# A change to a kernel

A Trainium2 kernel in raw Bass for eight cores. Each change is traced through the code before it is run; then its result is given, and at the end why.

## The inputs

From the reference program:

~~~python
kernel_name = 'mk_adaln_d1_jaxref_r8_8dbf39'
~~~

The reference program's inputs, by name, type and shape, before any split over the cores:

~~~text
L0_attn_x: float32 [8, 512, 128]
L0_attn_in_proj_w: float32 [256, 128]
L0_attn_in_proj_b: float32 [256]
L0_attn_conv_w: float32 [128, 1, 4]
L0_attn_conv_b: float32 [128]
L0_attn_A_log: float32 [128, 32]
L0_attn_B_w: float32 [32, 128]
L0_attn_B_b: float32 [32]
L0_attn_C_w: float32 [32, 128]
L0_attn_C_b: float32 [32]
L0_attn_dt_w: float32 [128, 128]
L0_attn_dt_b: float32 [128]
L0_attn_out_w: float32 [128, 128]
L0_attn_out_b: float32 [128]
L0_attn_ln_g: float32 [128]
L0_attn_ln_beta: float32 [128]
L0_ffn_Wg: float32 [128, 16]
L0_ffn_W1: float32 [16, 128, 256]
L0_ffn_b1: float32 [16, 256]
L0_ffn_W11: float32 [16, 128, 256]
L0_ffn_b11: float32 [16, 256]
L0_ffn_W2: float32 [16, 256, 128]
L0_ffn_b2: float32 [16, 128]
L0_ffn_Ws1: float32 [128, 512]
L0_ffn_bs1: float32 [512]
L0_ffn_Ws11: float32 [128, 512]
L0_ffn_bs11: float32 [512]
L0_ffn_Ws2: float32 [512, 128]
L0_ffn_bs2: float32 [128]
L0_c: float32 [8, 128]
L0_wmod: float32 [128, 768]
~~~

## The kernel

This version passes the check below. Parts that the changes do not touch are left out, as marked.

~~~python
from contextlib import ExitStack
import numpy as np
import concourse.bass as bass
from concourse import mybir
F32 = mybir.dt.float32
F32R = mybir.dt.float32r
ALU = mybir.AluOpType
ACT = mybir.ActivationFunctionType
AX = mybir.AxisListType
CORES = 8
T, D, N = 512, 128, 32
E, H, HS = 16, 256, 512
P = 128
TT = T // P
NB = 2
TB = T // NB
BT = TB // P
CHUNK = 64
KC = TB // CHUNK
DL = P // N
# ... lines 21 to 23 left out
SHARED = HS // H
NE = SHARED + E
MH = H // P
WE = 2 * H + MH * D + 2 * MH
# ... lines 28 to 31 left out
CONST = dict(ct=P, cols=16, ident=P, win=2 * D, wdt=D, wb=P, wc=P, alog_d=N, restart=TB, wout=D, wg=E,
             lng=D, lnb=D, order=E, ysel=2 * N - DL, sel=N, alog_t=TILES)
IN_B, CONV_W, CONV_B, B_B, C_B, DT_B, OUT_B, BS2 = 0, 2, 6, 7, 8, 9, 10, 11
SIZES = [6, 7, 7, 6, 6]
FIRST = [sum(SIZES[:i]) for i in range(len(SIZES))]
NG = len(SIZES)
GM = max(SIZES)
STEPS = NB * NG
NU = STEPS * KC
HALF = NU // NB
SEG = 2 * CHUNK + 1
BRING = CRING = 3
IRING = 2
SRING = 4
# ... lines 46 to 53 stand in the diff
    def __init__(self, eng, sem):
        self.eng, self.sem, self.n = eng, sem, 0
    def __call__(self, ins):
        ins.then_inc(self.sem, 1)
        self.n += 1
    def wait(self, but=0):
        self.eng.wait_ge(self.sem, self.n - but)
def schedule():
    def share(n, k):
        return range(-(-n * k // KC), -(-n * (k + 1) // KC))
    def sums(u):
        step, k = divmod(u, KC)
        out = []
        if k == 0 and step and step % NG == 0:
            out += [("ysum_last", u - 1)]
        elif k and step % NG == NG - 1:
            out += [("ysum_part", u - 1)]
# ... lines 71 to 77 stand in the diff
        if u < HALF:
            out += [("d", u), ("seed", u)]
        else:
            if x is not None:
                out += [("hid", x)] + [("h11", x + 1)] * (x + 1 < NE)
            out += [("seed", u)]
# ... lines 84 to 100 stand in the diff
        if k == 0:
            out += [("load_b", step + BRING - 1)] * (BRING <= step + BRING - 1 < STEPS)
        if k == KC - 1:
            out += [("load_c", step + CRING - 1)] * (CRING <= step + CRING - 1 < STEPS)
        if step + 1 < STEPS:
            n = SIZES[(step + 1) % NG]
            out += [("inv", (step + 1, j)) for j in (share(n, k) if step else range(n * max(k - 1, 0) // (KC - 1), n * k // (KC - 1)))]
        out += [("scan", u)]
        if u == 2:
            out += [("prod", 1)]
        if k == KC - 1 and u < HALF:
# ... lines 112 to 131 stand in the diff
            beside = beside + [("load_w", w)]
            w += 1
# ... lines 134 to 141 stand in the diff
        weights = [("load_w", w)] if w < NE else []
        w += len(weights)
        if v < len(first):
            items += unit(u, weights + first[v][0], None, first[v][1], [("norm2", 0)] * (v == 2))
        else:
            beside = list(weights)
# ... lines 148 to 164 stand in the diff
        if j == 3:
# ... lines 166 to 175 stand in the diff
    with ExitStack() as ctx:
        def sb(name, cols, dt=F32, parts=P):
            return ctx.enter_context(nc.sbuf_tensor(name, [parts, cols], dt))
        def bank(name, n=1):
            return ctx.enter_context(nc.psum_tensor(name, [P, 512 * n], F32))
# ... lines 181 to 193 left out
        wmod_sb, b2_sb = sb("wmod_sb", 6 * D), sb("b2_sb", D, F32, E)
        Wall = sb("WE", NE * WE)
        W = [Wall[:, k * WE:(k + 1) * WE] for k in range(NE)]
# ... lines 197 to 202 left out
        SA, CA, SB, CB, SAB = (mc[:, i:i + 1] for i in range(5))
        gab, sgn, mag = sb("gab", 2 * D), sb("sgn", 2 * D), sb("mag", 2 * D)
# ... lines 205 to 207 left out
        Xn, hT, hbT = sb("Xn", T), sb("hT", T), sb("hbT", T)
        XC = sb("XC", T + KW - 1)
        XS, ZG = sb("XS", T), sb("ZG", T)
# ... lines 211 to 216 left out
        SC = sb("SC", N)
        DD = [sb(f"DD{i}", GM * SEG) for i in range(2)]
        yg = sb("yg", TB)
        om, X2n = sb("om", TB), sb("X2n", TB)
        h2T = [sb(f"h2T{b}", TB) for b in range(NB)]
# ... lines 222 to 229 stand in the diff
        y_order = sb("y_order", P)
        h2H, h2L = sb("h2H", TB, F32R), sb("h2L", TB, F32R)
        W1H, W1L = ([sb(f"{n}{e}", 2 * H, F32R) for e in range(DEDICATED)] for n in ("W1H", "W1L"))
        with ExitStack() as ring:
            def rows_of(name, count):
                return [ring.enter_context(nc.sbuf_tensor(f"{name}{i}", [P, GM * TB], F32)) for i in range(count)]
            Bt, Ct, IV = rows_of("Bt", BRING), rows_of("Ct", CRING), rows_of("IV", IRING)
# ... lines 237 to 239 left out
        EB = [bank(f"e_{i}", 2) for i in range(2)]
        YSA = bank("y_sum")
        F0 = bank("f0")
        F12 = bank("f12", 2)
        F = [F0, F12[:, 0:512], F12[:, 512:1024]]
# ... lines 245 to 248 left out
        B0_PS = F[1][:, 0:SIZES[0] * CHUNK]
        XC_PARTS = [slice(0, TB + 2 * KW), slice(TB + 2 * KW, T)]
        O_PS = [F[0], EB[0][:, 0:512]]
        H2_PS = [F[1], EB[1][:, 0:512]]
        LG_PS = [F[2], EB[0][:, 512:1024]]
# ... lines 254 to 259 stand in the diff
            return u - (3 if u < HALF else 2)
        def h1_bank(x):
            return F[x % 2][:, :]
        def h11_bank(x):
# ... lines 264 to 276 stand in the diff
        b_loaded = [sem(f"b_loaded{i}") for i in range(BRING)]
        w_loaded = [sem(f"w_loaded{e}") for e in range(NE)]
        c_loaded = [sem(f"c_loaded{i}") for i in range(CRING)]
        g_loaded = [sem(f"g_loaded{i}") for i in range(GRING)]
        bc_stored = [sem(f"bc_stored{i}") for i in range(NB)]
        def s(name):
            return sems[name]
        def blk(t, b):
            return t[:, b * TB:(b + 1) * TB]
        def tiles(ap, w=D):
            return ap.rearrange("p (j d) -> p j d", d=w)
        def where(u):
            step, k = divmod(u, KC)
            b, g = divmod(step, NG)
            return step, k, b, FIRST[g], SIZES[g]
        def inverses_before(step):
            return 2 * SIZES[0] + sum(SIZES[j % NG] for j in range(step))
        def segs(t, n):
            return t[:, 0:n * SEG].rearrange("p (n e) -> p n e", e=SEG)
# ... lines 296 to 303 stand in the diff
                         ).then_inc(g_loaded[n % GRING], 16)
        block = ctx.enter_context(nc.Block())
        @block.sync
        def _(sp):
            def consts_in(a, z, done):
                sp.dma_start(cs[:, a:z], consts[:, a:z]).then_inc(s(done), 16)
            sp.dma_start(X[:, :], x).then_inc(s("ld_x"), 16)
            consts_in(at["ident"][0], at["wdt"][0], "ld_id")
            sp.wait_ge(s("ld_x"), 16)
# ... lines 313 to 318 stand in the diff
                r0 = b * 2 * N + row0 + n0
                src = BCD[r0:r0 + n, :].rearrange("n t -> (n t)")
                return sp.dma_start(tile[:, 0:n * TB], src.unsqueeze(0).broadcast_to([P, n * TB]))
            def store_rows(b):
                sp.wait_ge(s("bc_ready"), b + 1)
                sp.dma_start(BCD[b * 2 * N:(b + 1) * 2 * N, :], blk(BC, b)).then_inc(bc_stored[b], 16)
                sp.wait_ge(bc_stored[b], 16)
            def load_w(k):
                sp.dma_start(W[k], wexp[k]).then_inc(w_loaded[k], 16)
# ... lines 328 to 334 stand in the diff
                if what == "load_b":
                    sp.wait_ge(s("d_done"), KC * (i - BRING + 1))
                    rows(i, 0, Bt[i % BRING]).then_inc(b_loaded[i % BRING], 16)
                elif what == "load_c":
                    sp.wait_ge(s("ysum_done"), i - CRING + 1)
                    rows(i, N, Ct[i % CRING]).then_inc(c_loaded[i % CRING], 16)
                elif what == "store_rows":
                    store_rows(i)
                elif what == "load_w":
                    load_w(i)
# ... lines 345 to 357 stand in the diff
                    sp.dma_start(blk(out, i), blk(X2, i)).then_inc(s("stored"), 16)
            sp.wait_ge(s("stored"), 16 * NB)
        @block.gpsimd
        def _(pool):
            gp = nc.gpsimd
            own = Chain(pool, s("pool_own"))
            gp.memset(mexp[:, :], -0.5).then_inc(s("mexp_set"), 1)
            gp.memset(XC[:, :], 0.0).then_inc(s("xc_set"), 1)
            for t in bcols:
                gp.memset(t[:, :], 0.0).then_inc(s("bcols_ready"), 1)
            for t in DD:
                gp.memset(t[:, :], 0.0).then_inc(s("d_set"), 1)
            pool.wait_ge(s("d_set"), 2)
            for t in DD:
                gp.memset(segs(t, GM)[:, :, 0:1], HUGE).then_inc(s("d_set"), 1)
            pool.wait_ge(s("mexp_set"), 1)
            def inv_std(n, w):
                pool.wait_ge(s("var_ready"), n + 1)
                gp.tensor_tensor(rstd[:, 0:w], ve[:, 0:w], mexp[:, 0:w], ALU.pow).then_inc(s("rstd_ready"), 1)
            inv_std(0, TT)
            pool.wait_ge(s("ld_id"), 16)
            gp.tensor_copy(y_order[:, :].rearrange("p (g u l) -> p g u l", g=G, l=DL),
                           cst("ident").rearrange("p (u g l) -> p g u l", g=G, l=DL)).then_inc(s("order_ready"), 1)
            gp.tensor_tensor(bsel[:, :], cst("ident")[:, 0:NBIAS], cst("ident")[:, LOW:KB], ALU.add
                             ).then_inc(s("bsel_ready"), 1)
            for what, i in items:
# ... lines 384 to 390 stand in the diff
                                     ).then_inc(s("ub_done"), 1)
                    if i == 14:
                        own.wait()
                        gp.tensor_tensor(tiles(XG[:, :]), tiles(X[:, :]), gbias[:, :].unsqueeze(1).broadcast_to([P, TT, D]),
                                         ALU.add).then_inc(s("xg_done"), 1)
# ... lines 396 to 402 stand in the diff
                    pool.wait_ge(s("gab_in"), 2)
                    pool.wait_ge(s("ld_c2"), 32)
                    own(gp.tensor_scalar(sgn[:, :], gab[:, :], 0.0, 2.0, ALU.is_ge, ALU.mult))
                    own(gp.tensor_scalar(mag[:, :], mag[:, :], 0.25, None, ALU.max))
                    own.wait()
                    own(gp.tensor_scalar(sgn[:, :], sgn[:, :], -1.0, None, ALU.add))
                    own.wait()
                    own(gp.tensor_tensor(gab[:, :], sgn[:, :], mag[:, :], ALU.mult))
                    own.wait()
# ... lines 412 to 420 left out
                elif what == "mid1":
                    inv_std(1 + 2 * i, BT)
                elif what == "mid2":
                    inv_std(2 + 2 * i, BT)
                elif what == "lo" and i < DEDICATED:
# ... lines 426 to 446 stand in the diff
            ident = cst("ident")
            pe.wait_ge(s("sct_ready"), 1)
            pe.wait_ge(s("ld_m1"), 16)
            for m in range(2):
                last = mm(MOD_PS[:, m:m + 1], wmod_sb[:, m * D:(m + 1) * D], sct[:, 0:1], start=True, stop=True)
            last.then_inc(s("mod_ps"), 1)
            pe.wait_ge(s("ld_id"), 16)
            for j in range(TT):
                pe.wait_ge(s("xn_ready"), j + 1)
                tr(HT_PS[:, j * P:(j + 1) * P], Xn[:, j * P:(j + 1) * P], ident).then_inc(s("hT_ps"), 1)
            for n, r in enumerate(XC_PARTS):
                pe.wait_ge(s("hT_ready"), n + 1)
                mm(XC_PS[n][:, r], cst("win")[:, 0:D], hT[:, r], start=True, stop=True).then_inc(s("inp_ps"), 1)
            mm(Z_PS[:, :], cst("win")[:, D:2 * D], hT[:, :], start=True, stop=True).then_inc(s("inp_ps"), 1)
            pe.wait_ge(s("ld_c1"), 16)
            def steps(b):
# ... lines 463 to 465 left out
                cols = blk(XS, b)
                mm(BC_PS[b][0:N, :], cst("wb")[:, 0:N], cols, start=True, stop=True)
                mm(BC_PS[b][N:2 * N, :], cst("wc")[:, 0:N], cols, start=True, stop=True).then_inc(s("bc_ps"), 1)
                mm(DT_PS[b], cst("wdt"), cols, start=True, stop=True).then_inc(s("dt_ps"), 1)
# ... lines 470 to 479 left out
            pe.wait_ge(s("ld_m2"), 16)
# ... lines 481 to 486 left out
            pe.wait_ge(s("order_ready"), 1)
# ... lines 488 to 493 left out
            def first_layer(dst, x, c0):
                b, e = divmod(x, NE)
                to = [dst[:, m * TB:(m + 1) * TB] for m in range(MH)]
                if b == 0:
# ... lines 498 to 512 stand in the diff
                       start=m == 0, stop=False, skip_group_check=True)
                for m in range(MH):
                    last = mm(to[m], W[e][:, part[m]], h2T[b][:, :], start=False, stop=m == MH - 1, skip_group_check=True)
                return last
            def second(x):
                b, e = divmod(x, NE)
                if e == 0:
                    for j in range(BT):
                        mm(YACC[b][:, j * D:(j + 1) * D], col(BS2).broadcast_to([P, P]), ident, start=b > 0 and j == 0,
                           stop=False, skip_group_check=True)
# ... lines 523 to 536 stand in the diff
                    step, j = i
                    pe.wait_ge(s("prod_done"), KC * (step + 1))
                    if i == (0, 0):
                        pe.wait_ge(s("dtv_ready"), 2)
# ... lines 541 to 552 left out
                elif what == "res":
                    if i == 0:
                        pe.wait_ge(s("brows_ready"), 2)
                    else:
                        pe.wait_ge(s("prod_done"), NU - 1)
                    for j in range(BT):
                        cols = slice(j * P, (j + 1) * P)
                        mm(O_PS[i][:, cols], blk(hbT, i)[:, cols], ident, start=j == 0, stop=False, skip_group_check=True)
                elif what == "mid0":
                    pe.wait_ge(s("yg_done"), i + 1)
                    if i == 0:
                        pe.wait_ge(s("ld_c2"), 32)
                    for j in range(BT):
                        cols = slice(j * P, (j + 1) * P)
                        last = mm(O_PS[i][:, cols], yg[:, cols], cst("wout"), start=False, stop=j == BT - 1, skip_group_check=True)
                    last.then_inc(s("o_ps"), 1)
                elif what == "mid3":
                    pe.wait_ge(s("xn2_ready"), i + 1)
                    for j in range(BT):
# ... lines 572 to 593 stand in the diff
                    for layer in range(2):
                        last = tr(F[0][0:KB, layer * P:(layer + 1) * P], bcols[layer][:, :], ident)
                    last.then_inc(s("brows_ps"), 1)
                elif what == "h1":
# ... lines 598 to 604 stand in the diff
                        pe.wait_ge(s("a1_ready"), i - 1)
                    first_layer(h1_bank(i), i, 0).then_inc(s("h1_ps"), 1)
                elif what == "h11":
                    if i == 0:
                        pe.wait_ge(s("gT_ready"), 1)
                    elif i <= NE:
                        pe.wait_ge(s("hid_done"), i)
                    else:
                        if i == NE + 1:
                            pe.wait_ge(s("lg_read"), NB)
                        pe.wait_ge(s("hid_done"), i - 1)
                    first_layer(h11_bank(i), i, H).then_inc(s("h11_ps"), 1)
# ... lines 617 to 622 left out
        def _(act):
            A = nc.scalar.activation
            own = Chain(act, s("act_own"))
            a, z = at["ct"][0], at["ident"][0]
            act.dma_start(cs[:, a:z], consts[:, a:z]).then_inc(s("ld_ct"), 16)
            act.dma_start(wmod_sb[:, 0:2 * D], wmod[:, 0:2 * D]).then_inc(s("ld_m1"), 16)
            act.dma_start(wmod_sb[:, 2 * D:], wmod[:, 2 * D:]).then_inc(s("ld_m2"), 16)
            nc.scalar.preload_act_table_set("silu_and_others")
            act.wait_ge(s("ld_ct"), 16)
            A(sct[:, :], cst("ct"), ACT.Silu).then_inc(s("sct_ready"), 1)
            act.wait_ge(s("hT_ps"), TT)
            act.wait_ge(s("modc_ready"), 1)
            for r in XC_PARTS:
                A(hT[:, r], HT_PS[:, r], ACT.Identity, scale=CA, bias=SA).then_inc(s("hT_ready"), 1)
            act.wait_ge(s("xc_set"), 1)
            for n, r in enumerate(XC_PARTS):
                act.wait_ge(s("inp_ps"), n + 1)
                A(XC[:, XPAD + r.start:XPAD + r.stop], XC_PS[n][:, r], ACT.Identity, bias=col(IN_B)).then_inc(s("xc_ready"), 1)
            A(hbT[:, :], HT_PS[:, :], ACT.Identity, scale=CA, bias=SAB).then_inc(s("hT_ready"), 1)
            def xs(b):
                act.wait_ge(s("conv_done"), b + 1)
                A(blk(XS, b), blk(XS, b), ACT.Silu).then_inc(s("xs_ready"), 1)
            def soft(b):
                act.wait_ge(s("dtv_ready"), b + 1)
                A(blk(DT, b), blk(DT, b), ACT.Exp).then_inc(s("dte_ready"), 1)
                act.wait_ge(s("dte_ready"), b + 1)
                A(blk(DT, b), blk(DT, b), ACT.Ln, bias=1.0).then_inc(s("dtl_ready"), 1)
# ... lines 650 to 656 left out
            A(ZG[:, :], Z_PS[:, :], ACT.Silu, bias=col(IN_B + 1)).then_inc(s("z_ready"), 1)
# ... lines 658 to 662 left out
            own.wait()
            own(A(negA[:, :], absA[:, :], ACT.Identity, scale=-1.0))
            own.wait()
            for what, i in items:
                if what == "exp":
# ... lines 668 to 674 left out
                    for j in range(n):
                        last = A(eb(i)[:, j * SEG + 1:(j + 1) * SEG].rearrange("p (t w) -> p t w", w=2), c, ACT.Exp,
                                 scale=absA[:, n0 + j:n0 + j + 1])
# ... lines 678 to 685 left out
                elif what == "inv":
# ... lines 687 to 691 left out
                    A(IV[step % IRING][:, j * TB:(j + 1) * TB], blk(CC, b), ACT.Exp,
                      scale=negA[:, FIRST[g] + j:FIRST[g] + j + 1]).then_inc(s("inv_done"), 1)
                elif what == "soft":
                    soft(i)
                elif what == "mods":
                    act.wait_ge(s("modr_ps"), 1)
                    A(gab[:, :], MODR_PS[:, 0:2 * D], ACT.Identity).then_inc(s("gab_in"), 1)
                    A(mag[:, :], MODR_PS[:, 0:2 * D], ACT.Abs).then_inc(s("gab_in"), 1)
                    A(SB, MODC_PS[:, 0:1], ACT.Identity).then_inc(s("modb_ready"), 1)
                    A(CB, MODC_PS[:, 1:2], ACT.Identity, bias=1.0).then_inc(s("modb_ready"), 1)
                elif what == "sums":
                    ratios(i)
                elif what == "mid0" and i == 0:
                    nc.scalar.preload_act_table_set("exp_and_others")
# ... lines 706 to 714 stand in the diff
                        act.wait_ge(s("ysum_done"), STEPS)
                    nc.scalar.copy(W1H[i][:, :], W[i][:, 0:2 * H]).then_inc(s("hi_ready"), 1)
                elif what == "mid4":
                    act.wait_ge(s("lgd_ready"), i + 1)
                    A(ex[:, :], rp[:, :], ACT.Exp).then_inc(s("ex_ready"), 1)
                    if i:
                        nc.scalar.preload_act_table_set("silu_and_others")
                elif what == "gate_rows":
# ... lines 723 to 738 stand in the diff
                        last = nc.scalar.copy(brows[layer][0:KB, :], F[0][0:KB, layer * P:(layer + 1) * P])
                    last.then_inc(s("bhi_ready"), 1)
                elif what == "act1":
                    b, e = divmod(i, NE)
                    if i >= SRING:
                        act.wait_ge(s("hid_done"), i - SRING + 1)
                    act.wait_ge(s("h1_ps"), i + 1)
                    if b == 0:
                        A(S[i % SRING][:, :], h1_bank(i), ACT.Tanh, scale=0.5).then_inc(s("a1_ready"), 1)
                    else:
                        for m in range(MH):
                            last = A(S[i % SRING][:, m * TB:(m + 1) * TB], h1_bank(i)[:, m * TB:(m + 1) * TB], ACT.Silu,
                                     bias=W[e][:, WE_B1 + m:WE_B1 + m + 1])
                        last.then_inc(s("a1_ready"), 1)
        @block.vector
        def _(dve):
            V = nc.vector
            own = Chain(dve, s("dve_own"))
            def stats(src, n, w):
                for j in range(w):
                    own(V.bn_stats(st[:, 6 * j:6 * j + 6], src[:, j * P:(j + 1) * P]))
                own.wait()
                for j in range(w):
                    own(V.bn_aggr(mv[:, 2 * j:2 * j + 2], st[:, 6 * j:6 * j + 6]))
                own.wait()
                V.tensor_scalar(ve[:, 0:w], mv[:, 1:2 * w:2], EPS, None, ALU.add).then_inc(s("var_ready"), 1)
            dve.wait_ge(s("ld_x"), 16)
            stats(X, 0, TT)
            dve.wait_ge(s("rstd_ready"), 1)
            for j in range(TT):
                V.tensor_scalar(Xn[:, j * P:(j + 1) * P], X[:, j * P:(j + 1) * P], mv[:, 2 * j:2 * j + 1],
                                rstd[:, j:j + 1], ALU.subtract, ALU.mult).then_inc(s("xn_ready"), 1)
            dve.wait_ge(s("mod_ps"), 1)
            own(V.tensor_copy(mc[:, 0:2], MOD_PS[:, 0:2]))
            own.wait()
            own(V.tensor_scalar(CA, CA, 1.0, None, ALU.add))
            own(V.tensor_tensor(SAB, SA, col(OUT_B), ALU.add))
            own.wait()
# ... lines 777 to 779 left out
            dve.wait_ge(s("ld_c1"), 16)
            V.tensor_scalar(absA[:, :], cst("alog_d"), -5.0, 2.0, ALU.max, ALU.min).then_inc(s("abs_in"), 1)
            def conv(b):
# ... lines 783 to 786 left out
                for k in range(1, KW):
                    own.wait()
# ... lines 789 to 802 left out
            def sums(b):
# ... lines 804 to 806 left out
                own.wait()
                own(V.tensor_tensor_scan(c0, cst("restart"), dt, 0.0, ALU.mult, ALU.add))
                own.wait()
# ... lines 810 to 812 left out
                V.scalar_tensor_tensor(out=blk(U, b), in0=dt, scalar=-1.0 / LIMIT, in1=blk(XS, b),
                                       op0=ALU.mult, op1=ALU.mult).then_inc(s("u_ready"), 1)
# ... lines 815 to 819 left out
                V.scalar_tensor_tensor(out=ka[:, 1:KC], in0=c[:, 0:KC - 1, CHUNK - 1], scalar=-1.0,
                                       in1=c0[:, 1:KC, m], op0=ALU.mult, op1=ALU.subtract).then_inc(s("kap_ready"), 1)
# ... lines 822 to 831 left out
            def largest(best, src):
                own(V.tensor_reduce(best, e3(src), AX.X, ALU.max))
                own.wait()
            def first_largest(best, src, pick):
                own(V.tensor_tensor(e3(pick), e3(src), over_e(best), ALU.is_equal))
                own.wait()
                own(V.tensor_tensor(e3(pick), e3(pick), cst("order").unsqueeze(1).broadcast_to([P, BT, E]), ALU.mult))
                own.wait()
                own(V.tensor_reduce(place[:, :], e3(pick), AX.X, ALU.max))
                own.wait()
                own(V.tensor_tensor(e3(pick), e3(pick), over_e(place[:, :]), ALU.is_equal))
                own.wait()
            for what, i in items:
                if what == "ub" and i == 0:
                    dve.wait_ge(s("d_set"), 4)
# ... lines 847 to 849 left out
                    V.tensor_tensor(segs(DD[0], n)[:, :, 1:SEG:2], B0_PS.rearrange("p (n t) -> p n t", t=CHUNK),
                                    U[:, 0:CHUNK].unsqueeze(1).broadcast_to([P, n, CHUNK]), ALU.mult).then_inc(s("ub0_done"), 1)
                    dve.wait_ge(s("ub0_done"), 1)
                elif what == "seed":
                    step, k, b, n0, n = where(i)
                    dve.wait_ge(s("exp_done"), i + 1)
                    to = segs(eb(i), n)[:, :, 0]
                    if k:
                        if i == 1:
                            dve.wait_ge(s("r_ready"), 1)
                        own.wait()
# ... lines 861 to 867 left out
                elif what == "d":
# ... lines 869 to 873 left out
                    V.tensor_tensor(d, e, chunk(Bt[step % BRING], n, k) if i else d, ALU.mult).then_inc(s("d_done"), 1)
                elif what == "scan":
                    step, k, b, n0, n = where(i)
                    own.wait()
# ... lines 878 to 880 left out
                elif what == "save":
                    step, k, b, n0, n = where(i)
                    own.wait()
                    own(V.tensor_copy(SC[:, n0:n0 + n], segs(eb(i), n)[:, :, SEG - 1]))
                elif what == "prod":
                    step, k, b, n0, n = where(i)
                    dve.wait_ge(s("wc_done"), i + 1)
                    own.wait()
                    r = chunk(Ct[step % CRING], n, k)
                    V.tensor_tensor(r, segs(eb(i), n)[:, :, 2:SEG:2], r, ALU.mult).then_inc(s("prod_done"), 1)
# ... lines 891 to 893 left out
                    sums(i)
                elif what == "lo" and i >= DEDICATED:
                    dve.wait_ge(s("hi_ready"), i + 1)
                    V.tensor_tensor(W1L[i][:, :], W[i][:, 0:2 * H], W1H[i][:, :].bitcast(F32), ALU.subtract
# ... lines 898 to 903 stand in the diff
                    V.scalar_tensor_tensor(out=yg[:, :], in0=YSA[:, 0:TB], scalar=LIMIT, in1=blk(ZG, i),
                                           op0=ALU.mult, op1=ALU.mult).then_inc(s("yg_done"), 1)
                elif what == "mid1":
                    dve.wait_ge(s("o_ps"), i + 1)
# ... lines 908 to 913 left out
                elif what == "mid2":
                    own.wait()
                    dve.wait_ge(s("rstd_ready"), 2 + 2 * i)
# ... lines 917 to 921 left out
                    own.wait()
                    stats(blk(X2, i), 2 + 2 * i, BT)
                elif what == "norm2":
                    dve.wait_ge(s("rstd_ready"), 3 + 2 * i)
# ... lines 926 to 929 left out
                elif what == "mid4":
                    dve.wait_ge(s("lg_ps"), i + 1)
                    V.tensor_copy(lg[:, :], LG_PS[i][:, 0:BT * E]).then_inc(s("lg_read"), 1)
# ... lines 933 to 939 left out
                    own.wait()
# ... lines 941 to 943 left out
                    own.wait()
                elif what == "mid5":
                    dve.wait_ge(s("ex_ready"), i + 1)
                    own(V.tensor_tensor(ex[:, :], ex[:, :], pick1[:, :], ALU.mult))
                    own.wait()
                    own(V.tensor_reduce(gsum[:, :], e3(ex[:, :]), AX.X, ALU.add))
                    own.wait()
                    own(V.reciprocal(grec[:, :], gsum[:, :]))
                    own.wait()
                    V.tensor_tensor(e3(gt[:, :]), e3(ex[:, :]), over_e(grec[:, :]), ALU.mult).then_inc(s("gt_ready"), 1)
                elif what == "q":
                    dve.wait_ge(s("a1_ready"), i + 1)
                    V.scalar_tensor_tensor(out=S[i % SRING][:, :], in0=S[i % SRING][:, :], scalar=1.0, in1=h1_bank(i),
                                           op0=ALU.add, op1=ALU.mult).then_inc(s("q_done"), 1)
                elif what == "hid":
                    b, e = divmod(i, NE)
# ... lines 960 to 969 stand in the diff
                        V.scalar_tensor_tensor(out=HID[i % 2][:, :], in0=h11_bank(i), scalar=0.5, in1=S[i % SRING][:, :],
                                               op0=ALU.mult, op1=ALU.mult).then_inc(s("hid_done"), 1)
                    else:
                        for m in range(MH):
                            r = slice(m * TB, (m + 1) * TB)
                            last = V.scalar_tensor_tensor(out=HID[i % 2][:, r], in0=h11_bank(i)[:, r],
                                                          scalar=W[e][:, WE_B11 + m:WE_B11 + m + 1], in1=S[i % SRING][:, r],
                                                          op0=ALU.add, op1=ALU.mult)
                        last.then_inc(s("hid_done"), 1)
                elif what == "bias_low":
                    dve.wait_ge(s("bhi_ready"), 1)
# ... lines 981 to 989 stand in the diff
def kernel(**inputs):
    import concourse.bacc as bacc
    from concourse.bass_utils import run_bass_kernel_spmd
    arrays, shared = lay_out(inputs)
# ... lines 994 to 1003 left out
def lay_out(inputs):
# ... lines 1005 to 1013 left out
    cols = np.zeros((P, CONST["cols"]), np.float32)
# ... lines 1015 to 1017 left out
    cols[:, B_B] = np.tile(a("B_b"), DL)
    cols[:, C_B] = np.tile(a("C_b"), DL)
# ... lines 1020 to 1048 left out
~~~

## The check

Each version is built for the chip and then run in the instruction-level simulator with its race detector on. The run must end, and the outputs must be finite and agree with the reference within bounds. A version can fail by a data race, a semaphore race, a deadlock, NaN or inf, wrong values, a read of memory that it has not written, or a refusal by the build. The simulator fills memory that was never written with NaN and refuses most reads of bytes that still belong to an earlier tile.

## Change 1, to the kernel above

~~~diff
--- before.py
+++ after.py
@@ -46,8 +46,7 @@
 GRING = 4
 WE_B1, WE_B11 = WE - 2 * MH, WE - MH
 EARLY_W = 0
-DEDICATED, LOWS = 4, [0, 1, 2, 3, 6]
-GPE = 2
+DEDICATED, LOWS = 4, [0, 0, 0, 1, 3]
 NBIAS, LOW = NE * MH, 64
 KB = LOW + NBIAS
 class Chain:
@@ -71,7 +70,7 @@
         if step % NG:
             out += [("ysum", (step - 1, j)) for j in share(SIZES[(step - 1) % NG], k)]
         return out
-    def unit(u, beside=(), experts=None, late=(), before_d=()):
+    def unit(u, beside=(), experts=None, late=(), before_d=(), last=False):
         step, k = divmod(u, KC)
         x = experts
         out = []
@@ -84,17 +83,17 @@
         if u > 1:
             out += [("prod", 0 if u == 2 else u - 1), ("wc", u)]
         out += sums(u)
-        if x is not None:
+        if x is not None and not last:
             out += [("second", x)]
         if u >= HALF:
             out += list(before_d) + [("d", u)]
         ahead = u + (2 if u < HALF - 1 else 1)
         if ahead < NU and u != HALF - 2:
             out += [("exp", ahead)]
-        if u + 1 < NU:
+        if u + 1 < NU and u != 2:
             out += [("ub", u + 1)]
         if u == 1:
-            out += [("wc", 0), ("wc", 1)]
+            out += [("ub", 3), ("wc", 0), ("wc", 1)]
         out += list(beside)
         if x is not None:
             out += q(x + 2) * (x + 2 < NE) + h1(x + 4) * (x + 4 < NE)
@@ -112,20 +111,20 @@
             out += [("save", u)]
         return out + list(late)
     def h1(x):
-        return [("h1", x), ("act1", x)] + [("gate", x)] * (x >= NE)
+        return [("h1", x), ("act1", x)]
     def q(x):
         return [("q", x), ("gate", x)]
     def second_half(x):
         out = [("h11", x + 1)] * (NE + 1 < x + 1 < NB * NE) + [("hid", x)]
         if x + 2 < NB * NE:
             out += h1(x + 2)
-        out += [("second", x)]
-        e, wait = divmod(x - NE, 2)
-        return out + [("lo", DEDICATED + LOWS[-1] + e)] * (wait == 0 and e < NE - DEDICATED - LOWS[-1])
+        out += [("gate_t", 1)] * (x == NE + SHARED)
+        out += [("second", x)] + [("acc_from", 1)] * (x == NE + SHARED) + [("acc", x - 1)] * (x > NE + SHARED)
+        return out + [("lo", DEDICATED + LOWS[-1] + x - NE)] * (x - NE < NE - DEDICATED - LOWS[-1])
     items = [("exp", 0), ("ub", 0), ("steps", 1), ("exp", 1), ("ratios", 0)]
     w = EARLY_W
     for u in range(HALF):
-        beside = {0: [("inv0", 0), ("inv0", 1)], 1: [("inv0", 2)], 4: [("store_rows", 1), ("load_bias", 0)], 6: [("soft", 1)],
+        beside = {0: [("inv0", 0), ("inv0", 1), ("inv0", 2)], 4: [("store_rows", 1), ("load_bias", 0)], 6: [("soft", 1)],
                   7: [("sums", 1)], 8: [("mods", 0)], 9: [("guards", 0)], 10: [("bias", 0)], 12: [("brows", 0)],
                   14: [("bias_low", 0)], 16: [("res", 0)]}.get(u, [])
         if u >= 4 and w < NE:
@@ -134,8 +133,8 @@
         items += unit(u, beside)
     first = [([], [("gate_y", 0), ("mid0", 0)]),
              ([("warm", 6), ("mid1", 0)], [("mid2", 0), ("warm", 6)]),
-             ([("mid3", 0), ("h1", 0), ("h1", 1)], [("mid4", 0), ("act1", 0), ("act1", 1)]),
-             ([("mid5", 0)], [("h11", 0)] + q(0) + q(1) + h1(2) + h1(3) + [("gate_rows", 0)])]
+             ([("mid3", 0), ("logits", 0), ("h1", 0), ("h1", 1)], [("mid4", 0), ("act1", 0), ("act1", 1)]),
+             ([("mid5", 0), ("gate_t", 0)], [("h11", 0)] + q(0) + q(1) + h1(2) + h1(3) + [("gate_rows", 0)])]
     x, split = 0, 0
     for u in range(HALF, NU):
         v = u - HALF
@@ -148,17 +147,17 @@
             if v >= 8 and v % 3 == 0 and split < DEDICATED:
                 beside += [("hi", split), ("lo", split)]
                 split += 1
-            items += unit(u, beside, x)
+            items += unit(u, beside, x, last=u == NU - 1)
             x += 1
-    items += [("res", 1), ("prod", NU - 1), ("ysum_last", NU - 1), ("gate_y", 1)]
+    items += [("prod", NU - 1), ("ysum_last", NU - 1), ("gate_y", 1), ("res", 1)]
     rest = [[("hid", y)] + [("h11", y + 1)] * (y + 1 < NE) + [("second", y)] for y in range(x, NE)]
-    mids = [[("mid0", 1)], [("mid1", 1)], [("mid2", 1)], [("norm2", 1), ("mid3", 1)]]
+    mids = [[("mid0", 1), ("second", x - 1)], [("mid1", 1)], [("mid2", 1)], [("norm2", 1), ("mid3", 1)]]
     for j, m in enumerate(mids):
         items += m
         if rest:
             items += rest.pop(0)
             if not rest:
-                items += [("warm", 5)]
+                items += [("warm", 6)]
         if j < 3:
             items += [("hi", e) for e in range(DEDICATED + 5 * j, min(DEDICATED + 5 * j + 5, NE))]
         items += [("lo", e) for e in range(DEDICATED + LOWS[j], DEDICATED + LOWS[j + 1])]
@@ -166,10 +165,10 @@
             items += [("low_h2", 1)]
     for r in rest:
         items += r
-    items += [("h1", NE), ("h1", NE + 1), ("h11", NE), ("h11", NE + 1), ("mid4", 1), ("act1", NE), ("act1", NE + 1), ("mid5", 1)]
+    items += [("h1", NE), ("logits", 1), ("h1", NE + 1), ("h11", NE), ("h11", NE + 1), ("mid4", 1), ("act1", NE), ("act1", NE + 1), ("mid5", 1)]
     for y in range(NE, NB * NE):
         items += second_half(y) + [("fin", 0)] * (y == NE + 1)
-    items += [("fin", 1)]
+    items += [("acc", NB * NE - 1), ("fin", 1)]
     return items
 def build(nc, x, consts, wmod, wexp, b2, out):
     items = schedule()
@@ -222,8 +221,8 @@
         lg, pick1, pick2, rp, ex, gt = (sb(n, BT * E) for n in ("lg", "pick1", "pick2", "rp", "ex", "gt"))
         top, top2, place, gsum, grec = (sb(n, BT) for n in ("top", "top2", "place", "gsum", "grec"))
         gT = [sb(f"gT{b}", TB, F32, E) for b in range(NB)]
-        GRall = sb("GR", GRING * TB)
-        GR = [GRall[:, i * TB:(i + 1) * TB] for i in range(GRING)]
+        GR = [sb(f"GR{i}", TB)[:, :] for i in range(GRING)]
+        acc = sb("acc", TB)
         S = [sb(f"S{i}", MH * TB) for i in range(SRING)]
         HID = [sb(f"HID{i}", MH * TB) for i in range(2)]
         fy = sb("fy", TB)
@@ -254,6 +253,7 @@
         GT_PS = [F[2], EB[1][:, 0:512]]
         WARM_PS = F[2][:, 0:TB]
         YACC = [YSA[:, TB:2 * TB], EB[1][:, 512:512 + TB]]
+        Y_PS = [EB[0][:, 0:TB], YSA[:, 0:TB]]
         def eb(u):
             return [EB[0], EB[1], F12][u % 3] if u < HALF else EB[u % 2]
         def eb_before(u):
@@ -264,13 +264,13 @@
             b, e = divmod(x, NE)
             return [F[2][:, :], EB[0][:, 512:1024]][e % 2 if b else 0]
         BCD = nc.dram_tensor("bc_rows", (NB * 2 * N, TB), F32).ap()
-        GD = nc.dram_tensor("gate_rows", (NB * E, TB), F32).ap()
-        names = """ld_x ld_ct ld_id ld_c1 ld_c2 ld_m1 ld_m2 dve_own act_own mexp_set d_set xc_set var_ready rstd_ready
+        GD = nc.dram_tensor("gate_rows", (E, TB), F32).ap()
+        names = """b_first c_first ld_x ld_ct ld_id ld_c1 ld_c2 ld_m1 ld_m2 dve_own act_own mexp_set d_set xc_set var_ready rstd_ready
             xn_ready xg_done sct_ready mod_ps modr_ps modc_ready hT_ps hT_ready inp_ps xc_ready z_ready
             conv_done xs_ready dt_ps bc_ps dtv_ready dte_ready dtl_ready bc_ready c_ready u_ready kap_ready r_ready
             abs_in abs_ready exp_done inv_done ub_done wc_done d_done prod_done ysum_done yg_done
             o_ps x2_ready xn2_ready h2T_ps h2T_ready lg_ps lg_read lgd_ready ex_ready gt_ready gT_ps gT_ready gd_stored
-            h1_ps h11_ps a1_ready sg_ready gr_ps gr_ready q_done hid_done second_done out_ready stored order_ready
+            h1_ps h11_ps a1_ready sg_ready acc_done b2_ps acc_set q_done hid_done second_done out_ready stored order_ready
             bcols_ready bsel_ready brows_ps bhi_ready brows_ready
             bias_in gab_in modb_ready pool_own b0_ps ub0_done h2H_ready h2L_ready hi_ready lo_ready lod_ready""".split()
         sems = {n: sem(n) for n in names}
@@ -296,8 +296,7 @@
         def chunk(t, n, k):
             return t[:, 0:n * TB].rearrange("p (n t) -> p n t", t=TB)[:, :, k * CHUNK:(k + 1) * CHUNK]
         def gate_row(eng, x):
-            b, e = divmod(x, NE)
-            n = b * E + e - SHARED
+            n = x - SHARED
             if n >= GRING:
                 eng.wait_ge(s("sg_ready"), n - GRING + 1)
             eng.dma_start(GR[n % GRING], GD[n:n + 1, :].broadcast_to([P, TB])
@@ -313,6 +312,10 @@
             consts_in(at["wdt"][0], at["wout"][0], "ld_c1")
             consts_in(at["wout"][0], loaded, "ld_c2")
             sp.dma_start(b2_sb[:, :], b2).then_inc(s("ld_c2"), 16)
+            def first_rows(row0, tile, part):
+                n, cols = SIZES[0], slice(part * 2 * CHUNK, (part + 1) * 2 * CHUNK)
+                return sp.dma_start(tile[:, 0:n * TB].rearrange("p (n t) -> p n t", t=TB)[:, :, cols],
+                                    BCD[row0:row0 + n, cols].unsqueeze(0).broadcast_to([P, n, 2 * CHUNK]))
             def rows(step, row0, tile):
                 b, g = divmod(step, NG)
                 n0, n = FIRST[g], SIZES[g]
@@ -328,7 +331,10 @@
             for k in range(EARLY_W):
                 load_w(k)
             store_rows(0)
-            for i in range(BRING):
+            for part in range(2):
+                first_rows(0, Bt[0], part).then_inc(b_loaded[0] if part else s("b_first"), 16)
+                first_rows(N, Ct[0], part).then_inc(c_loaded[0] if part else s("c_first"), 16)
+            for i in range(1, BRING):
                 rows(i, 0, Bt[i]).then_inc(b_loaded[i], 16)
                 rows(i, N, Ct[i]).then_inc(c_loaded[i], 16)
             for what, i in items:
@@ -345,13 +351,7 @@
                 elif what == "load_bias":
                     sp.dma_start(bias_sb[:, :].rearrange("p (e b) -> p e b", e=NE),
                                  wexp[:, :, WE_B1:WE].rearrange("e p b -> p e b")).then_inc(s("bias_in"), 16)
-                elif what == "mid5" and i:
-                    sp.wait_ge(s("gT_ready"), 2)
-                    sp.dma_start(GD[E:2 * E, :], gT[1][:, :]).then_inc(s("gd_stored"), 16)
-                    sp.wait_ge(s("gd_stored"), 32)
-                    for e in range(SHARED + GPE, SHARED + GRING):
-                        gate_row(sp, NE + e)
-                elif what == "gate" and SHARED <= i % NE < NE - GRING:
+                elif what == "gate" and SHARED <= i < NE - GRING:
                     gate_row(sp, i + GRING)
                 elif what == "fin":
                     sp.wait_ge(s("out_ready"), i + 1)
@@ -384,7 +384,10 @@
                 if what == "ub" and i:
                     step, k, b, n0, n = where(i)
                     pool.wait_ge(s("u_ready"), b + 1)
-                    pool.wait_ge(b_loaded[step % BRING], 16 * (step // BRING + 1))
+                    if i == 1:
+                        pool.wait_ge(s("b_first"), 16)
+                    else:
+                        pool.wait_ge(b_loaded[step % BRING], 16 * (step // BRING + 1))
                     r = chunk(Bt[step % BRING], n, k)
                     u = U[:, b * TB + k * CHUNK:b * TB + (k + 1) * CHUNK]
                     gp.tensor_tensor(r, r, u.unsqueeze(1).broadcast_to([P, n, CHUNK]), ALU.mult
@@ -396,7 +399,10 @@
                 elif what == "wc":
                     step, k, b, n0, n = where(i)
                     pool.wait_ge(s("inv_done"), (i + 1) * SIZES[0] if i < 2 else inverses_before(step + 1))
-                    pool.wait_ge(c_loaded[step % CRING], 16 * (step // CRING + 1))
+                    if i < 2:
+                        pool.wait_ge(s("c_first"), 16)
+                    else:
+                        pool.wait_ge(c_loaded[step % CRING], 16 * (step // CRING + 1))
                     r = chunk(Ct[step % CRING], n, k)
                     gp.tensor_tensor(r, r, chunk(IV[step % IRING], n, k), ALU.mult).then_inc(s("wc_done"), 1)
                 elif what == "guards":
@@ -426,21 +432,13 @@
                     pool.wait_ge(s("hi_ready"), i + 1)
                     gp.tensor_tensor(W1L[i][:, :], W[i][:, 0:2 * H], W1H[i][:, :].bitcast(F32), ALU.subtract
                                      ).then_inc(s("lo_ready"), 1)
-                elif what == "gate":
-                    b, e = divmod(i, NE)
-                    if e >= SHARED:
-                        n = b * E + e - SHARED
-                        t = tiles(S[i % SRING][:, :], TB)
-                        if b:
-                            pool.wait_ge(s("a1_ready"), i + 1)
-                        else:
-                            pool.wait_ge(s("q_done"), i + 1)
-                        if E <= n < E + GPE:
-                            pool.wait_ge(s("gr_ready"), 1)
-                        else:
-                            pool.wait_ge(g_loaded[n % GRING], 16 * (n // GRING + (0 if b and n % GRING < GPE else 1)))
-                        gp.tensor_tensor(t, t, GR[n % GRING].unsqueeze(1).broadcast_to([P, MH, TB]), ALU.mult
-                                         ).then_inc(s("sg_ready"), 1)
+                elif what == "gate" and i >= SHARED:
+                    n = i - SHARED
+                    t = tiles(S[i % SRING][:, :], TB)
+                    pool.wait_ge(s("q_done"), i + 1)
+                    pool.wait_ge(g_loaded[n % GRING], 16 * (n // GRING + 1))
+                    gp.tensor_tensor(t, t, GR[n % GRING].unsqueeze(1).broadcast_to([P, MH, TB]), ALU.mult
+                                     ).then_inc(s("sg_ready"), 1)
         @block.tensor
         def _(pe):
             mm, tr = nc.tensor.matmul, nc.tensor.transpose
@@ -498,15 +496,17 @@
                     pe.wait_ge(w_loaded[e], 16)
                 part = [slice(c0 + m * P, c0 + (m + 1) * P) for m in range(MH)]
                 if b:
-                    pe.wait_ge(s("h2L_ready"), 1)
                     if e < DEDICATED:
                         pe.wait_ge(s("lo_ready"), e + 1)
                     else:
                         pe.wait_ge(s("lod_ready"), e - DEDICATED + 1)
                     for m in range(MH):
-                        mm(to[m], W1H[e][:, part[m]], h2H[:, :], start=True, stop=False)
-                        mm(to[m], W1H[e][:, part[m]], h2L[:, :], start=False, stop=False)
-                        last = mm(to[m], W1L[e][:, part[m]], h2H[:, :], start=False, stop=True)
+                        mm(to[m], W1H[e][:, part[m]], h2H[:, :], start=m == 0, stop=False, skip_group_check=True)
+                        mm(to[m], W1L[e][:, part[m]], h2H[:, :], start=False, stop=False, skip_group_check=True)
+                    if x == NE:
+                        pe.wait_ge(s("h2L_ready"), 1)
+                    for m in range(MH):
+                        last = mm(to[m], W1H[e][:, part[m]], h2L[:, :], start=False, stop=m == MH - 1, skip_group_check=True)
                     return last
                 for m in range(MH):
                     mm(to[m], brows[1 if c0 else 0][0:KB, :], bsel[0:KB, e * MH + m:e * MH + m + 1].broadcast_to([KB, TB]),
@@ -523,14 +523,21 @@
                 if e == SHARED:
                     pe.wait_ge(s("gT_ready"), b + 1)
                     for j in range(BT):
-                        mm(YACC[b][:, j * D:(j + 1) * D], gT[b][:, j * P:(j + 1) * P], b2_sb[:, :], start=False, stop=False,
-                           skip_group_check=True)
+                        last = mm(YACC[b][:, j * D:(j + 1) * D], gT[b][:, j * P:(j + 1) * P], b2_sb[:, :], start=False,
+                                  stop=b > 0 and j == BT - 1, skip_group_check=True)
+                    last.then_inc(s("b2_ps"), 1)
+                alone = b > 0 and e >= SHARED
+                to = Y_PS[e % 2] if alone else YACC[b]
+                if alone and e < SHARED + 2:
+                    pe.wait_ge(s("out_ready"), 1)
+                elif alone:
+                    pe.wait_ge(s("acc_done"), BT * (e - SHARED - 1))
                 pe.wait_ge(s("hid_done"), x + 1)
                 for m in range(MH):
                     for j in range(BT):
-                        last = mm(YACC[b][:, j * D:(j + 1) * D], HID[x % 2][:, m * TB + j * P:m * TB + (j + 1) * P],
-                                  W[e][:, 2 * H + m * D:2 * H + (m + 1) * D], start=False,
-                                  stop=e == NE - 1 and m == MH - 1, skip_group_check=True)
+                        last = mm(to[:, j * D:(j + 1) * D], HID[x % 2][:, m * TB + j * P:m * TB + (j + 1) * P],
+                                  W[e][:, 2 * H + m * D:2 * H + (m + 1) * D], start=alone and m == 0 and j == 0,
+                                  stop=(alone or e == NE - 1) and m == MH - 1, skip_group_check=True)
                 last.then_inc(s("second_done"), 1)
             for what, i in items:
                 if what == "ysum":
@@ -572,22 +579,21 @@
                         cols = slice(j * P, (j + 1) * P)
                         last = tr(H2_PS[i][:, cols], X2n[:, cols], ident)
                     last.then_inc(s("h2T_ps"), 1)
+                    if i:
+                        for _ in range(4):
+                            mm(WARM_PS, ident, blk(hbT, 1), start=True, stop=True)
+                        pe.wait_ge(s("h2H_ready"), 1)
+                elif what == "logits":
                     pe.wait_ge(s("h2T_ready"), i + 1)
                     for j in range(BT):
                         last = mm(LG_PS[i][:, j * E:(j + 1) * E], h2T[i][:, j * P:(j + 1) * P], cst("wg"),
                                   start=True, stop=True)
                     last.then_inc(s("lg_ps"), 1)
-                elif what == "mid5":
+                elif what == "gate_t":
                     pe.wait_ge(s("gt_ready"), i + 1)
                     for j in range(BT):
                         last = tr(GT_PS[i][0:E, TB + j * P:TB + (j + 1) * P], gt[:, j * E:(j + 1) * E], ident)
                     last.then_inc(s("gT_ps"), 1)
-                    if i:
-                        pe.wait_ge(s("gT_ready"), i + 1)
-                        for e in range(GPE):
-                            last = mm(O_PS[i][:, e * TB:(e + 1) * TB], ident[0:E, e:e + 1].broadcast_to([E, P]),
-                                      gT[i][:, :], start=True, stop=True)
-                        last.then_inc(s("gr_ps"), 1)
                 elif what == "brows":
                     pe.wait_ge(s("bcols_ready"), 6)
                     pe.wait_ge(s("modb_ready"), 2)
@@ -598,7 +604,8 @@
                     if i == 0:
                         pe.wait_ge(s("brows_ready"), 2)
                         pe.wait_ge(s("bsel_ready"), 1)
-                    pe.wait_ge(s("h2T_ready"), i // NE + 1)
+                    if i < NE:
+                        pe.wait_ge(s("h2T_ready"), 1)
                     if 2 <= i < NE + 2:
                         pe.wait_ge(s("q_done"), min(i - 1, NE))
                     elif i >= 2:
@@ -706,9 +713,9 @@
                 elif what == "mid3":
                     act.wait_ge(s("modb_ready"), 2)
                     act.wait_ge(s("h2T_ps"), i + 1)
-                    A(h2T[i][:, :], H2_PS[i][:, 0:TB], ACT.Identity, scale=CB, bias=SB).then_inc(s("h2T_ready"), 1)
                     if i:
                         A(h2H[:, :], H2_PS[i][:, 0:TB], ACT.Identity, scale=CB, bias=SB).then_inc(s("h2H_ready"), 1)
+                    A(h2T[i][:, :], H2_PS[i][:, 0:TB], ACT.Identity, scale=CB, bias=SB).then_inc(s("h2T_ready"), 1)
                 elif what == "hi":
                     if i == DEDICATED:
                         act.wait_ge(s("prod_done"), NU)
@@ -723,16 +730,15 @@
                     act.wait_ge(s("gd_stored"), 16)
                     for e in range(SHARED, SHARED + GRING):
                         gate_row(act, e)
-                elif what == "mid5":
+                elif what == "gate_t":
                     act.wait_ge(s("gT_ps"), i + 1)
                     nc.scalar.copy(gT[i][:, :], GT_PS[i][0:E, TB:2 * TB]).then_inc(s("gT_ready"), 1)
                     if i == 0:
                         act.wait_ge(s("gT_ready"), 1)
-                        act.dma_start(GD[0:E, :], gT[0][:, :]).then_inc(s("gd_stored"), 16)
-                    if i:
-                        act.wait_ge(s("sg_ready"), E)
-                        act.wait_ge(s("gr_ps"), 1)
-                        nc.scalar.copy(GRall[:, 0:GPE * TB], O_PS[i][:, 0:GPE * TB]).then_inc(s("gr_ready"), 1)
+                        act.dma_start(GD[:, :], gT[0][:, :]).then_inc(s("gd_stored"), 16)
+                elif what == "acc_from":
+                    act.wait_ge(s("b2_ps"), 2)
+                    nc.scalar.copy(acc[:, :], YACC[i]).then_inc(s("acc_set"), 1)
                 elif what == "brows":
                     act.wait_ge(s("brows_ps"), 1)
                     for layer in range(2):
@@ -898,6 +904,7 @@
                                     ).then_inc(s("lod_ready"), 1)
                 elif what == "low_h2":
                     dve.wait_ge(s("h2H_ready"), 1)
+                    dve.wait_ge(s("h2T_ready"), 2)
                     V.tensor_tensor(h2L[:, :], h2T[i][:, :], h2H[:, :].bitcast(F32), ALU.subtract).then_inc(s("h2L_ready"), 1)
                 elif what == "gate_y":
                     dve.wait_ge(s("ysum_done"), NG * (i + 1))
@@ -960,10 +967,10 @@
                     if i >= 2:
                         dve.wait_ge(s("second_done"), i - 1)
                     dve.wait_ge(s("h11_ps"), i + 1)
-                    if e >= SHARED:
-                        dve.wait_ge(s("sg_ready"), b * E + e - SHARED + 1)
-                    elif b:
+                    if b:
                         dve.wait_ge(s("a1_ready"), i + 1)
+                    elif e >= SHARED:
+                        dve.wait_ge(s("sg_ready"), e - SHARED + 1)
                     else:
                         dve.wait_ge(s("q_done"), i + 1)
                     if b == 0:
@@ -981,9 +988,26 @@
                     for layer in range(2):
                         V.tensor_tensor(brows[layer][LOW:KB, :], F[0][LOW:KB, layer * P:(layer + 1) * P],
                                         brows[layer][LOW:KB, :].bitcast(F32), ALU.subtract).then_inc(s("brows_ready"), 1)
+                elif what == "acc":
+                    e = i - NE
+                    dve.wait_ge(s("second_done"), i + 1)
+                    if e == SHARED:
+                        dve.wait_ge(s("gt_ready"), 2)
+                        dve.wait_ge(s("acc_set"), 1)
+                    else:
+                        dve.wait_ge(s("acc_done"), BT * (e - SHARED))
+                    for j in range(BT):
+                        r = slice(j * D, (j + 1) * D)
+                        V.scalar_tensor_tensor(out=acc[:, r], in0=Y_PS[e % 2][:, r],
+                                               scalar=gt[:, j * E + e - SHARED:j * E + e - SHARED + 1],
+                                               in1=acc[:, r], op0=ALU.mult, op1=ALU.add
+                                               ).then_inc(s("acc_done"), 1)
                 elif what == "fin":
                     dve.wait_ge(s("second_done"), NE * (i + 1))
-                    own(V.tensor_tensor(tiles(fy[:, :]), tiles(YACC[i]), gab[:, D:2 * D].unsqueeze(1).broadcast_to([P, BT, D]),
+                    if i:
+                        dve.wait_ge(s("acc_done"), BT * E)
+                    y = acc[:, :] if i else YACC[0]
+                    own(V.tensor_tensor(tiles(fy[:, :]), tiles(y), gab[:, D:2 * D].unsqueeze(1).broadcast_to([P, BT, D]),
                                         ALU.mult))
                     own.wait()
                     V.tensor_tensor(blk(X2, i), fy[:, :], blk(X2, i), ALU.add).then_inc(s("out_ready"), 1)
~~~

### Trace

1. Hunks in order.
- `LOWS` becomes [0,0,0,1,3]; `GPE` goes.
- `unit` gains `last`, skips `second` for it; `ub 3` moves from u=2 to u=1.
- `h1` loses its gate for x≥NE; `second_half` gains `gate_t`, `acc_from`, `acc` and a denser `lo`.
- `inv0 2` moves to u=0; `logits` and `gate_t` split out of mid4/mid5.
- The tail moves `res 1` and `second x-1`, and adds a final `acc`.
- `GR` becomes four tensors; new `acc`; `Y_PS` on EB[0] bank 0 and YSA; GD shrinks to E rows.
- Semaphores `b_first c_first acc_done b2_ps acc_set` in, `gr_ps gr_ready` out.
- First rows load in two halves; SP and Pool gate code is batch 0 only.
- `first_layer` reorders its split products; `second` writes `Y_PS`; warm matmuls in mid3; ACT swaps h2H/h2T; DVE gains `acc`.

2. Constants: KC=4, STEPS=10, NU=40, HALF=20, NE=18, SHARED=2, BT=2.

3. `lo` coverage. In the mids, j=0 and j=1 give none, j=2 gives lo 4, j=3 gives lo 5 and 6. `second_half` gives 7+(x-NE) for x-NE<11, so 7 to 17. Every index appears once and in order, as `lod_ready` counting needs. h1 for e=7 is issued in second_half(NE+5); lo 7 is in second_half(NE). The hi items (4–8, 9–13, 14–17) all stand in mids j=0..2. This closes.

4. First rows. Part 0 covers columns 0–127 (chunks 0 and 1) under `b_first`/`c_first`; part 1 covers 128–255 under `b_loaded[0]`/`c_loaded[0]`. Does any reader wait on the wrong half? ub 1 waits `b_first` 16; ub 2 and 3 wait `b_loaded[0]` 16. wc 0 and 1 wait `c_first`; wc 2 and 3 wait `c_loaded[0]` 16. Each semaphore has one DMA in flight, so 16 means all landed, which agrees with the Trainium skill's page on DMA. The reload for step 3 waits `d_done` 4, behind d 1, which stands behind ub 1; `b_loaded[0]` then reaches 32, the value step 3 waits for. Destination and source are both [128, 6, 128].

5. ub and inv0 order. Sequence on Pool: ub 1, ub 2, ub 3, wc 0, wc 1, then wc 2 at u=2, and wc 3 and ub 4 at u=3; counts stay in order. `inverses_before(1)` is 12+6=18, and the three inv0 items still precede step 1's inv, whose first trip is u=1. The inv0 body is left out, but the order among the three inv0 items is unchanged.

6. Tail order. Units v=4..19 use x=0..15, so x ends at 16. Does dropping second 15 from unit 39 starve anything? It is issued after mid0 1. hid 16 waits `second_done` 15 (second 14), hid 17 waits 16, already behind second 15 on PE. mid0 1 waits `yg_done` 2 from gate_y 1, which waits on ysum_last, issued earlier on PE. res 1 waits `prod_done` 39, so EB[0] (used by u=38) is free. No cycle.

7. Warm matmuls in mid3 1 write F[2]. Is an unread h11 there? `rest` holds y=16 and 17, popped at j=0 and j=1; second 17 waits `hid_done` 18, so DVE has finished reading F[2] before mid3 at j=3. h11 NE later starts with start=True on the same queue.

8. h2H and h2L. PE waits `h2H_ready` in mid3 1 before any batch 1 product; `h2L_ready` is waited only at x==NE, first in h1 NE, and later calls follow it in PE order. low_h2 waits h2H and `h2T_ready` 2. The bank holds both halves: m=0's start clears bits over the whole bank, and m=1's first product then overwrites where bits are clear, as the skill's PSUM page states; W1L and h2L then add. All three terms are present for each m.

9. logits 1 stands between h1 NE and h1 NE+1 and waits `h2T_ready` 2. h11 NE+1 shares EB[0] bank 1 with LG_PS[1] and waits `lg_read` 2; DVE mid4 needs only `lg_ps`, posted earlier on PE. Closes.

10. gate_t 1, in second_half(20), writes EB[1] bank 0 (columns 256–511). Its earlier reader is ACT's mid3; `gt_ready` 2 follows logits, which followed h2T, the later of the two ACT reads. ACT reaches its copy after act1 22, whose h1 22 precedes gate_t on PE. h1 22 needs lo 4 and `a1_ready` 21. No circular wait.

11. Y_PS. second 20 (e=2) writes EB[0] bank 0 and second 21 writes YSA columns 0–255, both after `out_ready` 1. Fin 0 reads YACC[0] in the YSA bank and posts that value; mid1's read of O_PS[1] and gate_y's read of YSA precede it on DVE, with consumers waiting. Fin 0 stands right after second_half(19), needing only `second_done` 18 from PE. e=4 waits `acc_done` 2 (acc of e=2), e=5 waits 4, e=17 waits 28 (acc of e=15). Reader and writer alternate banks. start only at m=0, j=0 lets j=1 overwrite onto clear bits.

12. Does the sum keep its value? Shared experts 18 and 19 plus the b2 term reach YACC[1]; `b2_ps` is 1 for batch 0 and 2 for batch 1, and acc_from waits 2 before the copy. EB[1] bank 1 is not written afterwards. `acc` multiplies rows of tile j by `gt[:, j*E+e-SHARED]`, a token on each partition, matching Y's [token, D] layout. Gating after the second layer equals gating S before it, because that layer is linear. in0 is the only PSUM tensor; the others are SBUF.

13. Accumulator waits: acc 20 waits `acc_set` and `gt_ready` 2; acc 21 waits 2; the last, acc 35 (e=17), waits 30 and raises it to 32, which equals BT*E in fin 1. acc 20 is placed after hid 21 on DVE; second 20 needs hid 20 only. hid 22 needs `second_done` 21. The pipeline proceeds.

14. S reuse: act1 i waits `hid_done` i-3, so hid i-4 is done; batch 1 hid waits `a1_ready` i+1 and no longer needs `sg_ready`. Batch 0 gates count 16, with row loads i+4 from 6 to 17 and `gd_stored` 16 for the only store.

15. Space: `acc` adds 1 KiB per partition; the total cannot be formed from the printed lines. Semaphores grow by three.

16. The riskiest new access is PE's start on Y_PS[1], which shares the YSA bank with YACC[0]; `pe.wait_ge(s("out_ready"), 1)` closes it, and `acc_done` closes its reuse. No fault was found, so a pass is forecast, with unprinted space and left-out lines as the residue.

Verdict before the run: it passes the check (chance of passing: 83 in 100).

### Result

The version passed the check. It also gave the right result on a Trainium2 chip.

## Why change 1 passed

A near version failed with a data race:

~~~text
PsumBankConflict: PSUM bank conflict (core 0): DVE READ(y_sum) and the earlier PE WRITE(y_sum) both use PSUM bank 4, partitions 0-31, and nothing orders them: the earlier instruction is PE instruction #360 and engine DVE is only synchronized with PE instructions through #354.
Prior Instruction I-1039 :  PE Matmult out=[dt.float32@y_sum_set+384:[[512, 128], [1, 128]]] in=[dt.float32@WE_set+12220:[[13896, 128], [1, 128]], dt.float32@HID1_set+384:[[512, 128], [1, 128]]] start_tensor_calc=False stop_tensor_calc=False tile_size=(128, 128) tile_position=(0, 0)  update:S[second_done]++1
[cut]
~~~

From that version to this one:

~~~diff
--- before.py
+++ after.py
@@ -150,7 +150,7 @@
             items += unit(u, beside, x, last=u == NU - 1)
             x += 1
-    items += [("prod", NU - 1), ("ysum_last", NU - 1), ("gate_y", 1), ("res", 1), ("second", x - 1)]
+    items += [("prod", NU - 1), ("ysum_last", NU - 1), ("gate_y", 1), ("res", 1)]
     rest = [[("hid", y)] + [("h11", y + 1)] * (y + 1 < NE) + [("second", y)] for y in range(x, NE)]
-    mids = [[("mid0", 1)], [("mid1", 1)], [("mid2", 1)], [("norm2", 1), ("mid3", 1)]]
+    mids = [[("mid0", 1), ("second", x - 1)], [("mid1", 1)], [("mid2", 1)], [("norm2", 1), ("mid3", 1)]]
     for j, m in enumerate(mids):
         items += m
~~~

The weak spot is `second` 15 (x-1 = 15), taken out of unit 39. It writes YACC[0] = `YSA[:, TB:2 * TB]`, and `gate_y` 1 has DVE read `YSA[:, 0:TB]`, the same bank. The Trainium skill's page on PSUM says two engines on one bank and quadrant collide even at disjoint columns.

In this version `("mid0", 1), ("second", x - 1)` puts `pe.wait_ge(s("yg_done"), i + 1)`, here 2, ahead of it on PE, so DVE's read has ended.

The near version placed it after `gate_y` and `res` but before `mid0`. DVE then waited only `ysum_done` 10, which an earlier matmul posts, so nothing ordered the pair. The message's write is that one: WE offset 12220 = 15·772 + 512 + 128, HID1 offset 384, output 384, i.e. expert 15, m=1, j=1. PE #354 plus two `res` and four `second` matmuls gives #360. The DVE read is not named; `gate_y` 1 is the likely one. The kernel before the change issued `second` 15 in unit 39, before the matmuls behind `ysum_done`, and the skill has matmuls complete in order.

The trace in hindsight. The forecast was right. Step 6 decided most: it set `second` 15 after `mid0` 1 and quoted its `yg_done` 2 wait. It asked only whether anything starved, and never closed the bank shared with `gate_y` 1. Step 16 ranked `Y_PS[1]` riskiest.

Step 13 is false in "second 20 needs hid 20 only": the code also has `pe.wait_ge(s("gT_ready"), b + 1)` (2) and `pe.wait_ge(s("out_ready"), 1)`. `gate_t` 1 and `fin` 0 stand before it, so the order still holds.

Step 1 is false in saying that `logits` was split out of mid4: the diff cuts its matmuls out of PE's `mid3` branch, and only `gate_t` comes out of `mid5`. No order argument rests on that slip.

Step 5 rested on the left-out `inv0` body and step 15 on an unprinted space total. The build and run settle both.

To carry over. When a matmul item moves past an item whose DVE read shares its PSUM bank, find the PE wait that puts the read first, even where the columns are disjoint.
